# Finer-grained startup: per-chunk Q/K weight and input loads, split first-batch part stores, and the cross-attention value bias moved from the tensor engine to GpSimd

A Trainium2 kernel in raw Bass, reviewed for correctness before it was run.

## The reference

~~~python
import numpy as np
import jax
import jax.numpy as jnp
def _softmax(x, axis=-1):
    return jax.nn.softmax(x, axis=axis)
def _gelu(x):
    return jax.nn.gelu(x, approximate=True)
def _silu(x):
    return jax.nn.silu(x)
def _sigmoid(x):
    return jax.nn.sigmoid(x)
def _layernorm(x, axis=-1, eps=1e-05):
    m = jnp.mean(x, axis=axis, keepdims=True)
    v = jnp.var(x, axis=axis, keepdims=True)
    return (x - m) / jnp.sqrt(v + eps)
def _scatter_add(tgt, idx, src, axis=0):
    return tgt.at[idx].add(src)
def _segment_sum(src, seg, n):
    return jax.ops.segment_sum(src, seg, n)
kernel_name = 'mk_decoder_postln_d1_seqx_r4_7e9924'
def setup_inputs(seed: int=0):
    np.random.seed(seed)
    _w = jnp.asarray
    def _rec_inputs():
        import jax
        import jax.numpy as jnp
        _rk = jax.random.key(seed)
        x = 7.22e-05 + 1 * jax.random.normal(jax.random.fold_in(_rk, 1), (4, 1024, 256), jnp.float32)
        _lenS = 1024 - jax.random.randint(jax.random.fold_in(_rk, 7), (4,), 0, max(1, 1024 // 4) + 1, jnp.int32)
        _lenS2 = 77 - jax.random.randint(jax.random.fold_in(_rk, 8), (4,), 0, max(1, 77 // 4) + 1, jnp.int32)
        _ctx_1024P = jax.random.normal(jax.random.fold_in(_rk, 11), (4, 16, 256), jnp.float32)
        _ctx_1024c = jax.random.dirichlet(jax.random.fold_in(_rk, 511), 0.3 * jnp.ones((16,), jnp.float32), (4, 77))
        _ctx_1024t = jnp.einsum('bsk,bkd->bsd', _ctx_1024c, _ctx_1024P)
        _ctx_1024t = _ctx_1024t * jax.lax.rsqrt(jnp.mean(jnp.square(_ctx_1024t)) + 1e-12) * 0.953939
        ctx_1024 = 4.13588e-05 + 0.999923 * (_ctx_1024t + 0.3 * jax.random.normal(jax.random.fold_in(_rk, 611), (4, 77, 256), jnp.float32))
        return (x, ctx_1024)
    x, ctx_1024 = _rec_inputs()
    def _L0_attn_setup():
        import jax, jax.numpy as jnp
        import numpy as np
        D_MODEL = 256
        NUM_HEADS = 16
        HEAD_DIM = D_MODEL // NUM_HEADS
        key = jax.random.key(seed)
        ks = jax.random.split(key, 5)
        B, S = (1, 1024)
        scale = 0.02
        return {'x': jax.random.normal(ks[0], (B, S, D_MODEL), dtype=jnp.float32), 'w_q': jax.random.normal(ks[1], (D_MODEL, D_MODEL), dtype=jnp.float32) * scale, 'w_k': jax.random.normal(ks[2], (D_MODEL, D_MODEL), dtype=jnp.float32) * scale, 'w_v': jax.random.normal(ks[3], (D_MODEL, D_MODEL), dtype=jnp.float32) * scale, 'w_o': jax.random.normal(ks[4], (D_MODEL, D_MODEL), dtype=jnp.float32) * scale}
    _L0_attn_all = _L0_attn_setup()
    _L0_attn_in = {k: v for k, v in _L0_attn_all.items() if k in ('w_q', 'w_k', 'w_v', 'w_o')}
    del _L0_attn_all
    def _L0_xattn_setup():
        import jax, jax.numpy as jnp
        import numpy as np
        B, S, D = (4, 512, 256)
        KEY_DIM, VALUE_DIM = (256, 256)
        BETA = 1.0 / np.sqrt(D)
        key = jax.random.key(seed)
        ks = jax.random.split(key, 9)
        inv = 1.0 / np.sqrt(D)
        return {'query': jax.random.normal(ks[0], (B, S, D), dtype=jnp.float32), 'key': jax.random.normal(ks[1], (B, S, D), dtype=jnp.float32), 'value': jax.random.normal(ks[2], (B, S, D), dtype=jnp.float32), 'Wq': jax.random.normal(ks[3], (D, KEY_DIM), dtype=jnp.float32) * inv, 'bq': jnp.zeros((KEY_DIM,), dtype=jnp.float32), 'Wk': jax.random.normal(ks[4], (D, KEY_DIM), dtype=jnp.float32) * inv, 'bk': jnp.zeros((KEY_DIM,), dtype=jnp.float32), 'Wv': jax.random.normal(ks[5], (D, VALUE_DIM), dtype=jnp.float32) * inv, 'bv': jnp.zeros((VALUE_DIM,), dtype=jnp.float32)}
    _L0_xattn_all = _L0_xattn_setup()
    _L0_xattn_in = {k: v for k, v in _L0_xattn_all.items() if k in ('Wq', 'bq', 'Wk', 'bk', 'Wv', 'bv')}
    del _L0_xattn_all
    def _L0_ffn_setup():
        import jax, jax.numpy as jnp
        import numpy as np
        B, S, H, F, E, K = (4, 512, 256, 1024, 8, 2)
        key = jax.random.key(seed)
        ks = jax.random.split(key, 4)
        sc = lambda d: 1.0 / np.sqrt(d)
        return {'x': jax.random.normal(ks[0], (B, S, H), jnp.float32), 'gate_w': jax.random.normal(ks[1], (H, E), jnp.float32) * sc(H), 'gate_b': jnp.zeros((E,), jnp.float32), 'w1': jax.random.normal(ks[2], (E, H, F), jnp.float32) * sc(H), 'b1': jnp.zeros((E, F), jnp.float32), 'w2': jax.random.normal(ks[3], (E, F, H), jnp.float32) * sc(F), 'b2': jnp.zeros((E, H), jnp.float32)}
    _L0_ffn_all = _L0_ffn_setup()
    _L0_ffn_in = {k: v for k, v in _L0_ffn_all.items() if k in ('gate_w', 'gate_b', 'w1', 'b1', 'w2', 'b2')}
    del _L0_ffn_all
    return {'x': x, 'ctx_1024': ctx_1024, 'L0_attn_w_q': _L0_attn_in['w_q'], 'L0_attn_w_k': _L0_attn_in['w_k'], 'L0_attn_w_v': _L0_attn_in['w_v'], 'L0_attn_w_o': _L0_attn_in['w_o'], 'L0_xattn_Wq': _L0_xattn_in['Wq'], 'L0_xattn_bq': _L0_xattn_in['bq'], 'L0_xattn_Wk': _L0_xattn_in['Wk'], 'L0_xattn_bk': _L0_xattn_in['bk'], 'L0_xattn_Wv': _L0_xattn_in['Wv'], 'L0_xattn_bv': _L0_xattn_in['bv'], 'L0_ffn_gate_w': _L0_ffn_in['gate_w'], 'L0_ffn_gate_b': _L0_ffn_in['gate_b'], 'L0_ffn_w1': _L0_ffn_in['w1'], 'L0_ffn_b1': _L0_ffn_in['b1'], 'L0_ffn_w2': _L0_ffn_in['w2'], 'L0_ffn_b2': _L0_ffn_in['b2']}
def reference(x, ctx_1024, L0_attn_w_q, L0_attn_w_k, L0_attn_w_v, L0_attn_w_o, L0_xattn_Wq, L0_xattn_bq, L0_xattn_Wk, L0_xattn_bk, L0_xattn_Wv, L0_xattn_bv, L0_ffn_gate_w, L0_ffn_gate_b, L0_ffn_w1, L0_ffn_b1, L0_ffn_w2, L0_ffn_b2):
    import jax
    import jax.numpy as jnp
    def _L0_attn_ref(x, w_q, w_k, w_v, w_o):
        import jax, jax.numpy as jnp
        import numpy as np
        D_MODEL = 256
        NUM_HEADS = 16
        HEAD_DIM = D_MODEL // NUM_HEADS
        B, S, _ = x.shape
        q = x @ w_q.T
        k = x @ w_k.T
        v = x @ w_v.T
        q = q.reshape(B, S, NUM_HEADS, HEAD_DIM)
        k = k.reshape(B, S, NUM_HEADS, HEAD_DIM)
        v = v.reshape(B, S, NUM_HEADS, HEAD_DIM)
        scale = HEAD_DIM ** (-0.5)
        scores = jnp.einsum('bqhd,bkhd->bhqk', q, k) * scale
        weights = jax.nn.softmax(scores, axis=-1)
        out = jnp.einsum('bhqk,bkhd->bqhd', weights, v)
        concat = out.reshape(B, S, D_MODEL)
        return concat @ w_o.T
    def _L0_xattn_ref(query, key, value, Wq, bq, Wk, bk, Wv, bv):
        import jax, jax.numpy as jnp
        import numpy as np
        B, S, D = (4, 512, 256)
        KEY_DIM, VALUE_DIM = (256, 256)
        BETA = 1.0 / np.sqrt(D)
        q = query @ Wq + bq
        k = key @ Wk + bk
        v = value @ Wv + bv
        scores = jnp.einsum('bik,bjk->bij', q, k)
        A = jax.nn.softmax(BETA * scores, axis=-1)
        return jnp.einsum('bij,bjk->bik', A, v)
    def _L0_ffn_ref(x, gate_w, gate_b, w1, b1, w2, b2):
        import jax, jax.numpy as jnp
        import numpy as np
        B, S, H, F, E, K = (4, 512, 256, 1024, 8, 2)
        Bb, Ss, Hh = x.shape
        xf = x.reshape(-1, Hh)
        gate = jax.nn.softmax(xf @ gate_w + gate_b)
        topv, topi = jax.lax.top_k(gate, K)
        topv = topv / topv.sum(-1, keepdims=True)
        combine = (jax.nn.one_hot(topi, gate.shape[-1], dtype=xf.dtype) * topv[..., None]).sum(1)
        def body(acc, p):
            w1e, b1e, w2e, b2e, ce = p
            h = jax.nn.relu(xf @ w1e + b1e)
            y = h @ w2e + b2e
            return (acc + y * ce[:, None], None)
        acc0 = jnp.zeros_like(xf)
        out, _ = jax.lax.scan(body, acc0, (w1, b1, w2, b2, combine.T))
        return out.reshape(Bb, Ss, Hh)
    x = _layernorm(x + _L0_attn_ref(x, L0_attn_w_q, L0_attn_w_k, L0_attn_w_v, L0_attn_w_o), axis=-1)
    x = _layernorm(x + _L0_xattn_ref(x, ctx_1024, ctx_1024, L0_xattn_Wq, L0_xattn_bq, L0_xattn_Wk, L0_xattn_bk, L0_xattn_Wv, L0_xattn_bv), axis=-1)
    x = _layernorm(x + _L0_ffn_ref(x, L0_ffn_gate_w, L0_ffn_gate_b, L0_ffn_w1, L0_ffn_b1, L0_ffn_w2, L0_ffn_b2), axis=-1)
    return x
_drawn_inputs = setup_inputs
def setup_inputs(seed=0):
    import zlib
    import numpy as np
    out = dict(_drawn_inputs(seed))
    spreads = {'L0_xattn_bq': (0.0, 0.1),
     'L0_xattn_bk': (0.0, 0.8),
     'L0_xattn_bv': (0.0, 0.1),
     'L0_ffn_gate_b': (0.0, 0.1),
     'L0_ffn_b1': (0.0, 0.1),
     'L0_ffn_b2': (0.0, 0.1)}
    factors = {'L0_attn_w_q': 8.0, 'L0_attn_w_k': 7.082, 'L0_attn_w_v': 3.494, 'L0_attn_w_o': 4.366}
    for name, (base, spread) in spreads.items():
        noise = np.random.default_rng([zlib.crc32(name.encode()), seed]).standard_normal(out[name].shape)
        drawn = base * np.exp(spread * noise) if base else spread * noise
        out[name] = jnp.asarray(drawn.astype(out[name].dtype))
    for name, factor in factors.items():
        out[name] = (out[name] * factor).astype(out[name].dtype)
    return out
~~~

## The kernel before

This version passed the check below.

Parts that the change does not touch are left out, as marked.

~~~python
from contextlib import ExitStack
import numpy as np
import concourse.bass as bass
from concourse import mybir
F32, BF16 = mybir.dt.float32, mybir.dt.bfloat16
I32, U32 = mybir.dt.int32, mybir.dt.uint32
ALU, ACT, AX = mybir.AluOpType, mybir.ActivationFunctionType, mybir.AxisListType
P = 128
B, S, D = 4, 1024, 256
C = 77
CP = 96
H, HD = 16, 16
NE, F = 8, 1024
KD = D // P
TB = S // P
NT = B * TB
FT = F // P
NH = B * H
EPS = 1e-5
BETA = D ** -0.5
STACK = 6 * HD
FULL = STACK + 3
ROWS_E = B * S + P
FFN_TILES = 2 * NT + NE - 1
SPARE = FFN_TILES - 2 * NT
X_ROWS = NE * ROWS_E + SPARE * P
PAYLOAD = 260
Y_ROWS = B * S + (NE + SPARE) * P
YP_ROWS = 2 * Y_ROWS
PER = H // KD
QC = S // 4
# ... lines 32 to 45 left out
def build_program(nc, x, xT, wqT, wkT, wvT, woT, ctxT, cWqT, cbq, cWk, cbk, cWv, cbv,
# ... lines 47 to 52 left out
    g.xe_dram = nc.dram_tensor("x_by_expert", [X_ROWS, PAYLOAD], F32).ap()
    g.y_dram = nc.dram_tensor("y_parts", [YP_ROWS, D], F32).ap()
    with ExitStack() as st:
        def sb(n, s, d=F32): return st.enter_context(nc.sbuf_tensor(n, s, d))
        def sem(n, **kw): return Ticks(st.enter_context(nc.semaphore(n)), **kw)
# ... lines 58 to 84 left out
def stream(nc, g):
    PAIRS = NH * TB // 2
    HP = TB // 2
    BP = PAIRS // B
    TURN = 8
    TURNS = PAIRS // TURN
    DELAY = TB + 1
    LEAD = 2 * HP
    RING = 4
    HALF = S // 2
    SCALE = float(HD) ** -0.5
    VW = 32
    GROUPS = 8
    WEIGHTS = [*range(KD), *range(2 * KD + 1, 2 * KD + 1 + B), *range(KD, 2 * KD + 1)]
    CONSTANTS = 7
    CROSS_LOADS = 7
    XR = 2
    XS = 4
    TAGS = 6
    ZEROS = -(-YP_ROWS // (SPARE * P))
    PAST = Y_ROWS
    OWN, WEIGHT, OTHER, TOKEN = (slice(D + i, D + i + 1) for i in range(4))
    EARLY = 3 * TB + 1
    SHIFT = 2
    PER_BANK = FT // 2
    MOVED = 2 * (PAIRS - 6)
    LAST_GROUP = NH // PER - 1
    UP_CHUNKS = (range(0, 6), range(6, 12), range(12, KD * FT))
    CHUNKS = (range(0, 3), range(3, 6), range(6, FT))
    GATE = slice(D, D + NE)
    RANK = [slice(D + NE + i * TB * NE, D + NE + (i + 1) * TB * NE) for i in range(2)]
    Q_ROWS, K_ROWS = "lmh", "hml"
    g.w1_loads = NE * KD
    MAIN_PROJ = TURNS - DELAY
    MAIN_GATE = MAIN_PROJ - 1
# ... lines 120 to 132 left out
    def in_pa(n):
        return n >= 2 * (PAIRS - LEAD) + 2
    def group(b, i):
        c, m = (i // 4, i // 2 % 2) if b else (i // 2 % 2, i // 4)
        return c, m, i % 2
    def nth(b, i):
        return (b - 1) * TB + i + 1
    with ExitStack() as st:
        def sb(n, s, d=F32): return st.enter_context(nc.sbuf_tensor(n, s, d))
        def ps(n, s, d=F32): return st.enter_context(nc.psum_tensor(n, s, d))
        def sem(n): return st.enter_context(nc.semaphore(n))
        q_dram = nc.dram_tensor("q_parts", [NH, 3 * HD, S], BF16).ap()
        k_dram = nc.dram_tensor("k_parts", [NH, 3 * HD, S], BF16).ap()
        o_dram = nc.dram_tensor("attention_out", [NH, P, QC], F32).ap()
        m_dram = nc.dram_tensor("minus_maxima", [NH, 32, P], BF16).ap()
        r_dram = nc.dram_tensor("reciprocals", [NH // PER, P, S // HD], F32).ap()
# ... lines 149 to 161 left out
        vs = [spaces[1][:, i * TB * VW:(i + 1) * TB * VW].rearrange("p (t d) -> p t d", t=TB) for i in range(2)]
        o_sb = [spaces[1][:, 512 + i * QC:512 + (i + 1) * QC] for i in range(2)]
        o_rep = spaces[2][:, :]
        w1_room = g.w1_sb[:, :, :, :].rearrange("p e k f -> p (e k f)")
        c_x = w1_room[:, 0:KD * B * C].rearrange("p (k n) -> p k n", k=KD)
        c_w = w1_room[:, 1024:1024 + 3 * KD * D].rearrange("p (i k d) -> p i k d", i=3, k=KD)
        c_k = w1_room[:, 3072:3072 + KD * B * C].rearrange("p (k n) -> p k n", k=KD)
        c_bk = sb("c_bk", [P, KD])
        c_bq = sb("c_bq", [P, KD])
        c_bv = w1_room[0:1, 3840:3840 + D]
        fold = sb("fold", [P, B, KD, C])
        fold_b = sb("fold_b", [P, B * C])
        cv = sb("cv", [CP, B, D])
        o_sums = [sb(f"o_sums{i}", [P, S // HD]) for i in range(2)]
        neg = [sb(f"neg{i}", [P, TB]) for i in range(2)]
        left = sb("left", [P, TB])
        neg_parts = [sb(f"neg_parts{i}", [P, 32], BF16) for i in range(2)]
        neg_turned = [sb(f"neg_turned{i}", [P, 32], BF16) for i in range(2)]
        x0 = g.flat[:, 0:KD * S].rearrange("p (k s) -> p k s", k=KD)
# ... lines 181 to 240 left out
        def ex_of(n):
            return last_ex[n % 4] if n >= MOVED else ex[:, n % 4]
        def proj_bank(j):
            return (pb[0] if j == MAIN_PROJ else px)[:, 0:D]
        def rep_bank(half):
            return (px, pb[1])[half]
        pH = [pa[i][:, :].rearrange("p (f t) -> p f t", f=FT) for i in range(2)]
        pX = [bank[:, 0:D].rearrange("p (k t) -> p k t", k=KD) for bank in (px, px, po)]
        pY = [pb[i][:, 0:D] for i in range(2)]
        w_in, v_in, x_in, x_next = [sem(f"w_in_{n}") for n in "qk"], sem("v_in"), [sem(f"x_in{c}") for c in range(2)], sem("x_next")
        const_in, cross_in = sem("const_in"), sem("cross_in")
        first_out = [[sem(f"first_out_{n}{m}") for n in "qk"] for m in range(KD)]
        parts_out = [sem(f"parts_out_{n}") for n in "qk"]
        loaded = [sem(f"loaded{i}") for i in range(RING)]
        neg_stored = [sem(f"neg_stored{i}") for i in range(2)]
        rows_in = [sem(f"rows_in{i}") for i in range(RING)]
        o_stored = [sem(f"o_stored{i}") for i in range(2)]
        o_back, sums_back = ([sem(f"{n}{i}") for i in range(2)] for n in ("o_back", "sums_back"))
        recs_stored, reps_in = sem("recs_stored"), sem("reps_in")
        x1_in = [sem(f"x1_in{i}") for i in range(XR)]
        zeros_in, spare_in, pads_in = sem("zeros_in"), sem("spare_in"), sem("pads_in")
        first_rows, second_rows = ([sem(f"{n}{i}") for i in range(B)] for n in ("first_rows", "second_rows"))
        first_made, first_h, first_rest, first_m, first_l, first_v = (
            sem(f"first_{n}") for n in ("made", "h", "rest", "m", "l", "v"))
        qk_made, v_made, h_done, v_done, rest_done, m_done, l_done = (
            sem(n) for n in ("qk_made", "v_made", "h_done", "v_done", "rest_done", "m_done", "l_done"))
        weights_mm, weights_made = sem("weights_mm"), sem("weights_made")
        a_done, max_done, b_done, e_done, pv_done = (sem(n) for n in ("a_done", "max_done", "b_done", "e_done", "pv_done"))
        v_ready, neg_split, neg_t, o_out = sem("v_ready"), sem("neg_split"), sem("neg_t"), sem("o_out")
        rec_made, scaled = sem("rec_made"), sem("scaled")
        last_back, last_rec, last_rep, last_scaled = (sem(f"last_{n}") for n in ("back", "rec", "rep", "scaled"))
        picks_made = sem("picks_made")
        projected, turned_1, scored, p_turned, crossed, turned_2, gated, ranked = (
            sem(n) for n in ("projected", "turned_1", "scored", "p_turned", "crossed", "turned_2", "gated", "ranked"))
        b_copied, soft_done, p_copied, c_copied, gap_exped = (
            sem(n) for n in ("b_copied", "soft_done", "p_copied", "c_copied", "gap_exped"))
# ... lines 277 to 283 left out
        ROUTE = ["top_f", "hot_0", "hot_1", "both", "gap", "count_0", "count", "rank", "base", "run", "pos", "region",
# ... lines 285 to 287 left out
        TABLE = ["full_i", "shift", "tiles", "cum", "past", "expert", "weighted", "before", "row", "rows_128", "row_at",
# ... lines 289 to 296 left out
        b2_in = sem("b2_in")
        settled_pool, settled_act = sem("settled_pool"), sem("settled_act")
        x3_in, out_rows = sem("x3_in"), sem("out_rows")
        c_both, c_sum, c_stat, c_aggr, c_var, c_rstd_done, c_normed = (
            sem(n) for n in ("c_both", "c_sum", "c_stat", "c_aggr", "c_var", "c_rstd_done", "c_normed"))
        def load_w2(eng, e, f=slice(0, FT)):
            eng.dma_start(g.w2_sb[:, e, f], g.w2[e][:, f]).then_inc(g.w2_in.sem, 16)
        def load_first_x(eng, c, k):
            eng.dma_start(x0[:, k, c * HALF:(c + 1) * HALF], g.xT[k * P:(k + 1) * P, c * HALF:(c + 1) * HALF]
                          ).then_inc(x_in[c], 16)
        def load_w_qk(eng, which):
            eng.dma_start(w_qk[:, which], (g.wqT, g.wkT)[which].rearrange("(k p) n -> p k n", p=P)).then_inc(w_in[which], 16)
        W2_LOADS = NE + 1
        halves = [slice(i * FT // 2, (i + 1) * FT // 2) for i in range(2)]
        def number(eng, tile, which):
            top_row = X_ROWS - P if which == 0 else NE - 1
            return eng.value_load(g.table[0:1, which, tile:tile + 1], min_val=0, max_val=top_row)
        def wide(ap, tile_last, n):
            return (ap.rearrange("p (o e) -> p o e", o=1) if tile_last else ap.rearrange("p (t o) -> p t o", o=1)
                    ).to_broadcast([P, n, NE])
        SET_UP = RING + 7
# ... lines 318 to 335 left out
            if s >= 4 and j is not None:
                return ((b_copied, j + 1), (soft_done, j + 1), (p_copied, j + 1), (mixed, j + 1))[s - 4]
            return None
        with nc.Block() as block:
            @block.sync
            def _(sp):
                def store_group(b, i):
                    c, m, which = group(b, i)
                    dram, rows = ((q_dram, Q_ROWS), (k_dram, K_ROWS))[which]
                    if b == 0:
                        sp.wait_ge(first_l, i + 1)
                        source, landed = first_part[i], first_out[m][which]
                    else:
                        n = nth(b, i)
                        sp.wait_ge(l_done, n)
                        if n > 2:
                            sp.wait_ge(parts_out[which], 48 * ((n - 1) // 2))
                        source, landed = part[:, which], parts_out[which]
                    head = b * H + m * PER
                    for r, name in enumerate(rows):
                        sp.dma_start(dram[head:head + PER, HD * r:HD * (r + 1), c * HALF:(c + 1) * HALF],
                                     source[:, "hml".index(name), :]).then_inc(landed, 16)
                def load(i):
                    b, m = divmod(i // PER, KD)
                    if i >= RING:
                        sp.wait_ge(b_done, 2 * TB * (i - RING + 1))
                        settle(sp, g.settled_dma)
                    if i % PER == 0:
                        for which in range(2):
                            if b == 0:
                                sp.wait_ge(first_out[m][which], 96)
                            else:
                                sp.wait_ge(parts_out[which], 48 * (4 * (b - 1) + 3 + m))
                    at = 0
                    for n in (3, 2, 1):
                        rows = slice(at, at + HD * n)
                        sp.dma_start(qs[i % RING][rows, :], q_dram[i, HD * (3 - n):3 * HD]).then_inc(loaded[i % RING], 16)
                        sp.dma_start(ks[i % RING][rows, :], k_dram[i, 0:HD * n]).then_inc(loaded[i % RING], 16)
                        at += HD * n
                def store_neg(i):
                    sp.wait_ge(neg_t, i + 1)
                    sp.dma_start(m_dram[i].rearrange("c (q r) -> q c r", q=4),
# ... lines 378 to 385 left out
                def load_out(i):
# ... lines 387 to 389 left out
                    if i == 0:
                        sp.wait_ge(first_made, GROUPS + TB)
                    if i == H:
                        sp.wait_ge(spare_in, 16)
# ... lines 394 to 402 left out
                    if n == LAST_GROUP:
# ... lines 404 to 407 left out
                        if i == NH - 1:
                            sp.dma_start(o_last[4 * h:4 * h + 4, :], by_dim[HD]).then_inc(last_back, 16)
                    else:
                        sp.dma_start(o_sums[n % 2][HD * h:HD * (h + 1), :], by_dim[HD].rearrange("j (x q) -> j x q", x=4)
# ... lines 412 to 415 left out
                def load_reps(n):
# ... lines 417 to 420 left out
                    by_head = r_dram[n].rearrange("(h c) q -> h (c q)", h=PER).rearrange("h (o s) -> h o s", o=1)
                    sp.dma_start(o_rep[:, :], by_head.to_broadcast([PER, HD, S])).then_inc(reps_in, 16)
                def load_x(n):
                    b, c = n // 2 + 1, n % 2
                    if n:
                        sp.wait_ge(v_made, 4 * n)
                        settle(sp, g.settled_dma)
                    for k in range(KD):
                        sp.dma_start(xs[:, k, :], g.xT[k * P:(k + 1) * P, b * S + c * HALF:b * S + (c + 1) * HALF]
                                     ).then_inc(x_next, 16)
                def load_x1(j):
                    if j >= XR:
                        sp.wait_ge(mixed, j - XR + 1)
                        settle(sp, g.settled_dma)
                    sp.dma_start(x1[:, j % XR, :], g.x[j * P:(j + 1) * P, :]).then_inc(x1_in[j % XR], 16)
                def load_w1(n):
                    if n == 0:
                        sp.wait_ge(weights_made, len(WEIGHTS))
                        settle(sp, g.settled_dma)
                    sp.dma_start(g.w1_sb[:, n // KD, n % KD, :], g.w1[n // KD, n % KD * P:(n % KD + 1) * P, :]
                                 ).then_inc(g.w1_in.sem, 16)
                def load_xg(tile):
                    row = number(sp, tile, 0)
                    if tile >= XS:
                        sp.wait_ge(kept, tile - XS + 1)
                        sp.wait_ge(turned_x, tile - XS + 1)
                        sp.wait_ge(c_both, tile - XS + 1)
                        settle(sp, g.settled_dma)
                    sp.dma_start(xg[tile % XS][:, :], g.xe_dram[bass.ds(row, P), :]).then_inc(xg_in[tile % XS], 16)
                load_w_qk(sp, 0)
                for c in range(2):
                    load_first_x(sp, c, 0)
                sp.dma_start(w_v[:, :, :], g.wvT.rearrange("(k p) n -> p k n", p=P)).then_inc(v_in, 16)
                for i in range(4):
                    store_group(0, i)
                load(0)
                load(1)
                for i in range(4, GROUPS):
                    store_group(0, i)
                load(2)
                load_x(0)
                store_neg(0)
                load_rows(0)
                for i in range(NH):
                    turn, late_half = divmod(i, 2)
                    n, s = divmod(i, PER)
                    if i + 3 < NH:
                        load(i + 3)
                    if late_half and turn % 4 == 3 and (c := turn // 4 + 1) < 2 * (B - 1):
                        load_x(c)
                    if i + 1 < NH:
# ... lines 472 to 495 left out
                    if n and s == 1:
                        if n == 1:
                            for m in range(KD):
                                for which in range(2):
                                    sp.wait_ge(first_out[m][which], 96)
                        load_reps(n - 1)
                    if i:
# ... lines 503 to 523 left out
                    if i == H + g.w1_loads:
                        sp.dma_start(b2_sb[:, :, :].rearrange("p e d -> p (e d)"),
                                     g.b2.rearrange("(a e) d -> a (e d)", a=1).to_broadcast([P, NE * D])).then_inc(b2_in, 16)
                    if i == NH - 4:
                        for b in range(2):
                            sp.wait_ge(second_rows[b], 16 * TB)
                        sp.wait_ge(table_1, len(TABLE))
                        sp.wait_ge(scored, 2 * TB)
                        for tile in range(XS):
                            load_xg(tile)
                    if i == 3 * H + 3:
                        for which in range(2):
                            sp.wait_ge(parts_out[which], 48 * 4 * (B - 1))
                        sp.wait_ge(v_ready, 3 * H)
                        sp.wait_ge(v_done, TB * (B - 1))
# ... lines 539 to 544 left out
                for tile in range(FFN_TILES):
# ... lines 546 to 548 left out
                    if 0 < tile <= FFN_TILES - XS:
                        if tile - 1 + XS == EARLY:
                            sp.wait_ge(table_2, len(TABLE_2))
                            for b in range(2, B):
                                sp.wait_ge(second_rows[b], 16 * TB)
# ... lines 554 to 557 left out
                        if e == 0:
                            sp.wait_ge(pads_set, 1)
                            sp.wait_ge(pads_at, 1)
                        row = sp.value_load(pad_i[0:1, e:e + 1], min_val=0, max_val=X_ROWS - P)
                        sp.dma_start(g.xe_dram[bass.ds(row, P), :], pad_rows[e]).then_inc(pads_in, 16)
                sp.wait_ge(out_rows, 16 * FFN_TILES)
            @block.gpsimd
            def _(pool):
                one = g.ones[:, :]
                for c in range(2):
                    pool.wait_ge(x_in[c], 16 * KD)
                pool.dma_start(c_x[:, :, :], g.ctxT.rearrange("(k p) n -> p k n", p=P)).then_inc(cross_in, 16)
                for i, w in enumerate((g.cWk, g.cWqT, g.cWv)):
                    pool.dma_start(c_w[:, i], w.rearrange("(k p) n -> p k n", p=P)).then_inc(cross_in, 16)
                pool.dma_start(c_bk[:, :], g.cbk).then_inc(cross_in, 16)
                pool.dma_start(c_bq[:, :], g.cbq).then_inc(cross_in, 16)
                pool.dma_start(c_bv[:, :], g.cbv.rearrange("(a n) -> a n", a=1)).then_inc(cross_in, 16)
                pool.wait_ge(set_up, SET_UP)
                def values(i):
                    b = i // H
                    if i >= 2:
                        pool.wait_ge(pv_done, HP * (i - 1))
                    if i == 0:
                        pool.wait_ge(first_v, TB)
                    elif i % H == 0:
                        pool.wait_ge(v_done, TB * b)
# ... lines 584 to 598 left out
                def lower_parts(b, i):
                    which = i % 2
                    n = nth(b, i)
                    pool.wait_ge(rest_done, n)
                    pool.tensor_copy(part[:, which, 1, :], rest[:, n % 2, :]).then_inc(m_done, 1)
                    pool.wait_ge(m_done, n)
                    pool.tensor_tensor(part[:, which, 2, :], rest[:, n % 2, :], part[:, which, 1, :], ALU.subtract
                                       ).then_inc(l_done, 1)
                def scale_heads(n):
                    b, k = divmod(n, KD)
                    pool.wait_ge(o_back[n % 2], 16 * PER * (n // 2 + 1))
                    pool.wait_ge(reps_in, 16 * (n + 1))
                    pool.tensor_tensor(g.attn_t[:, b % 2, k, :], g.attn_t[:, b % 2, k, :], o_rep[:, :], ALU.mult
# ... lines 612 to 650 left out
                pool.dma_start(g.gate_sb[:, :, :], g.gate_w.rearrange("(k p) n -> p k n", p=P)).then_inc(const_in, 16)
                pool.dma_start(g.gate_b_sb[:, :], g.gate_b.rearrange("(a n) -> a n", a=1).to_broadcast([P, NE])).then_inc(const_in, 16)
                pool.dma_start(g.woT_sb[:, :, :], g.woT.rearrange("(k p) n -> p k n", p=P)).then_inc(const_in, 16)
                pool.dma_start(g.b1_sb[:, :], g.b1T).then_inc(const_in, 16)
                split(0)
                for p in range(PAIRS):
                    i, quarter = divmod(p, HP)
                    turn, s = divmod(p, TURN)
                    j, before = tile_of(p)
                    b = next_batch(p)
                    if s == 0 and before is not None:
                        spread_2(before)
                    if quarter == 0 and i + 1 < NH:
                        split(i + 1)
                        values(i + 1)
                    if s == 1 and b:
                        lower_parts(b, turn % TB)
                    if s == 3 and j is not None:
                        spread_1(j)
                    n, r = divmod(p, HP * PER)
                    if n and r == TURN:
                        scale_heads(n - 1)
                    done, since = divmod(turn - DELAY, TB)
                    done -= 1
                    if done >= 0 and s in (2, 3, 5, 6):
# ... lines 676 to 749 left out
            def _(pe):
                def whole(out, lhsT, rhs, start, stop):
                    return pe.matmul(out, lhsT, rhs, start=start, stop=stop)
                def quarters(out, lhsT, rhs, start, stop):
# ... lines 754 to 766 left out
                def cross_weights(n, k):
                    i, bank = WEIGHTS[n], banks[n % 2]
                    if k == 0:
                        if n == 0:
                            pe.wait_ge(cross_in, 16 * CROSS_LOADS)
                        if n < 2:
                            pe.wait_ge(first_v, 5 + n)
                        else:
                            pe.wait_ge(weights_made, n - 1)
                        if i == KD:
                            pe.wait_ge(weights_made, KD)
                    first, last = k == 0, k == KD - 1
                    if i < KD:
                        mm = whole(bank[:, 0:B * C], c_w[:, 0, k, i * P:(i + 1) * P], c_x[:, k, :], first, last)
                    elif i < 2 * KD:
                        mm = whole(bank[:, 0:B * C], c_w[:, 1, k, (i - KD) * P:(i - KD + 1) * P], c_k[:, k, :], first, last)
                    elif i == 2 * KD:
                        mm = whole(bank[0:1, 0:B * C], c_bq[:, k:k + 1], c_k[:, k, :], first, last)
                    else:
                        b = i - 2 * KD - 1
                        mm = whole(bank[0:C, 0:D], c_x[:, k, b * C:(b + 1) * C], c_w[:, 2, k, :], first, False)
                        if last:
                            mm = whole(bank[0:C, 0:D], g.ones[0:1, 0:C], c_bv[:, :], False, True)
                    if last:
                        mm.then_inc(weights_mm, 1)
                def proj(j):
                    b, t = divmod(j, TB)
                    if j == 0:
                        pe.wait_ge(const_in, 16 * CONSTANTS)
                    if j > MAIN_PROJ:
                        pe.wait_ge(last_scaled, 2)
                    else:
                        pe.wait_ge(scaled, KD * (b + 1))
                    product = quarters if j <= MAIN_PROJ else whole
                    for k in range(KD):
                        mm = product(proj_bank(j), g.attn_t[:, b % 2, k, t * P:(t + 1) * P], g.woT_sb[:, k, :], k == 0, k == KD - 1)
                    mm.then_inc(projected, 1)
                def turn_1(j):
                    pe.wait_ge(norm_1_done, j + 1)
                    for k in range(KD):
                        mm = pe.transpose(px[:, k * P:(k + 1) * P], x1[:, j % XR, k * P:(k + 1) * P], g.ident[:, :])
                    mm.then_inc(turned_1, 1)
                def score(j):
                    pe.wait_ge(b_copied, j + 1)
# ... lines 811 to 813 left out
                    product = quarters if j < MAIN_PROJ else whole
                    for k in range(KD):
                        product(out, turned_b[:, k, :], fold[:, b, k, :], k == 0, False)
                    product(out, g.ones[:, :], fold_b[:, cols], False, True).then_inc(scored, 1)
                def turn_p(j):
                    pe.wait_ge(soft_done, j + 1)
                    pe.transpose(px[0:CP, 0:P], pr[:, :], g.ident[:, :]).then_inc(p_turned, 1)
                def cross(j):
                    pe.wait_ge(p_copied, j + 1)
                    product = quarters if j < MAIN_PROJ else whole
                    product(px[:, 0:D], prT[:, :], cv[:, j // TB, :], True, True).then_inc(crossed, 1)
                def turn_2(j):
                    b, t = divmod(j, TB)
                    pe.wait_ge(norm_2_done, j + 1)
                    for k in range(KD):
                        mm = pe.transpose(px[:, k * P:(k + 1) * P], pay[b % 2][:, t, k * P:(k + 1) * P],
                                          g.ident[:, :])
                    mm.then_inc(turned_2, 1)
                def gate(j):
                    pe.wait_ge(c_copied, j + 1)
                    product = quarters if j < MAIN_GATE else whole
                    for k in range(KD):
                        mm = product(px[:, GATE], turned_c[:, k, :], g.gate_sb[:, k, :], k == 0, k == KD - 1)
                    mm.then_inc(gated, 1)
                def ranks(b):
                    pe.wait_ge(route, routed(b, "both"))
                    flat = both[:, :, :].rearrange("p t e -> p (t e)")
                    product = quarters if b < B - 2 else whole
                    product(px[:, RANK[0]], g.below[:, :], flat, True, True)
                    product(px[:, RANK[1]], g.ones[:, :], flat, True, True).then_inc(ranked, 1)
                def turn_x(tile):
                    pe.wait_ge(xg_in[tile % XS], 16 * (tile // XS + 1))
# ... lines 846 to 849 left out
                    for k in range(KD):
                        mm = pe.transpose(pX[min(tile, 2)][:, k, :], xg[tile % XS][:, k * P:(k + 1) * P], g.ident[:, :])
                    mm.then_inc(turned_x, 1)
                def side(p):
                    turn, s = divmod(p, TURN)
# ... lines 855 to 863 left out
                    elif s == 0:
                        c, m, which = group(b, turn % TB)
                        pe.wait_ge(x_next, 32 * (2 * (b - 1) + c + 1))
                        project_qk(quarters, px, xs, slice(0, HALF), m, which).then_inc(qk_made, 1)
                    elif s == 1:
                        turn_2(before)
# ... lines 870 to 885 left out
                def score_max(n):
# ... lines 887 to 891 left out
                    for half in range(2):
                        mm = quarters(pa[n % 2][:, half * HALF:(half + 1) * HALF],
                                      qs[i % RING][0:STACK, t * P:(t + 1) * P],
                                      ks[i % RING][0:STACK, half * HALF:(half + 1) * HALF], True, True)
                    mm.then_inc(a_done, 1)
                def score_exp(n, half):
                    i, t = divmod(n, TB)
# ... lines 899 to 905 left out
                    quarters(score_bank(n, half), ks[i % RING][:, t * P:(t + 1) * P],
                             qs[i % RING][:, half * HALF:(half + 1) * HALF], True, True).then_inc(b_done, 1)
                def sums(n):
                    i, t = divmod(n, TB)
# ... lines 910 to 912 left out
                            pe.wait_ge(o_out, i)
                    pe.wait_ge(e_done, 2 * n + 2)
                    for j in range(4):
                        mm = pe.matmul(po[32 * j:32 * j + VW, 0:QC], vs[i % 2][:, t, :],
                                       ex_of(n)[:, j * QC:(j + 1) * QC], start=t == 0, stop=t == TB - 1,
                                       tile_position=(0, 32 * j))
                    if n % 2:
                        mm.then_inc(pv_done, 1)
                pe.wait_ge(set_up, 1)
                for _ in range(12):
                    whole(banks[1][:, 0:P], g.ones[:, :], g.ones[:, :], True, True)
                pe.wait_ge(x_in[0], 16 * KD)
                for i in range(GROUPS):
                    c, m, which = group(0, i)
                    if i < 2:
                        pe.wait_ge(w_in[which], 16)
                    if i == 2:
                        pe.wait_ge(x_in[1], 16 * KD)
                    if i >= 4:
                        pe.wait_ge(first_rest, i - 3)
                    project_qk(whole, banks[i % 4], x0, slice(c * HALF, (c + 1) * HALF), m, which).then_inc(first_made, 1)
                pe.wait_ge(v_in, 16)
                for t in range(TB):
                    if t < 4:
                        pe.wait_ge(first_rest, t + 5)
                    else:
                        pe.wait_ge(first_v, t - 3)
                    project_v(whole, banks[t % 4], x0, t * P).then_inc(first_made, 1)
                for k in range(KD):
                    cross_weights(0, k)
# ... lines 943 to 948 left out
                pe.wait_ge(first_v, TB)
                pe.wait_ge(weights_made, len(WEIGHTS))
                for p in range(PAIRS):
                    score_exp(2 * p, 0)
# ... lines 953 to 966 left out
                def up(tile, chunk):
# ... lines 968 to 971 left out
                    for i in chunk:
# ... lines 973 to 978 left out
                        if f == FT - 1:
                            mm.then_inc((half_done, up_done)[k], 1)
                def down(tile, chunk, e):
                    if chunk[0] == 0:
# ... lines 983 to 991 left out
                    if chunk[-1] == FT - 1:
                        mm.then_inc(down_done, 1)
                def last_reps():
                    pe.wait_ge(picks_made, 4)
# ... lines 996 to 1052 left out
            def _(act):
# ... lines 1054 to 1090 left out
                def high_part(b, i):
# ... lines 1092 to 1094 left out
                    if n > 2:
                        act.wait_ge(parts_out[which], 48 * ((n - 1) // 2))
                    else:
                        act.wait_ge(first_out[0][which], 96)
                    act.copy(part[:, which, 0, :], px[:, :]).then_inc(h_done, 1)
                def copy_1(j):
                    act.wait_ge(turned_1, j + 1)
# ... lines 1102 to 1129 left out
                def behind(p):
# ... lines 1131 to 1139 left out
                    elif s == 3 and b:
                        i = turn % TB
                        act.wait_ge(v_made, nth(b, i))
                        if i == 0 and b >= 2:
                            act.wait_ge(v_ready, H * (b - 1))
                        take_v(px, b, i, v_done)
                    elif s == 4 and j is not None:
                        copy_1(j)
                    elif s == 6 and j is not None:
                        copy_p(j)
                    if s == 5 and j is not None:
                        soft(j)
                    done, since = divmod(turn - DELAY, TB)
                    if s == 7 and since == 0 and done >= 1:
                        gap_exp(done - 1)
                load_first_x(act, 0, 1)
                load_w_qk(act, 1)
                load_first_x(act, 1, 1)
                for i in range(GROUPS):
                    first_high(i)
                    if i:
                        first_middle(i - 1)
                first_middle(GROUPS - 1)
                for t in range(TB):
                    act.wait_ge(first_made, GROUPS + t + 1)
                    take_v(banks[t % 4], 0, t, first_v)
                act.wait_ge(set_up, SET_UP)
                for n in range(len(WEIGHTS)):
                    take_weights(n)
                for m in range(KD):
                    for which in range(2):
                        act.wait_ge(first_out[m][which], 96)
                for p in range(PAIRS):
                    exponentials(2 * p)
# ... lines 1174 to 1181 left out
                def relu(tile):
# ... lines 1183 to 1189 left out
                    ins.then_inc(relu_done, 1)
                act.wait_ge(table_1, len(TABLE))
                act.wait_ge(const_in, 16 * CONSTANTS)
                relu(0)
                for i in range(2):
                    act.wait_ge(o_stored[i], 16 * NH // 2)
                for tile in range(FFN_TILES):
# ... lines 1197 to 1199 left out
                    if tile == EARLY - 1:
                        act.wait_ge(table_2, len(TABLE_2))
                    if tile + 1 < FFN_TILES:
                        relu(tile + 1)
# ... lines 1204 to 1215 left out
            def _(dve):
                def first_remainder(i):
                    dve.wait_ge(first_h, i + 1)
                    if i >= 2:
                        dve.wait_ge(first_l, i - 1)
                    dve.tensor_tensor(rest[:, i % 2, :], banks[i % 4][:, :], first_part[i][:, 0, :], ALU.subtract
                                      ).then_inc(first_rest, 1)
                def first_low(i):
                    dve.wait_ge(first_m, i + 1)
                    dve.tensor_tensor(first_part[i][:, 2, :], rest[:, i % 2, :], first_part[i][:, 1, :], ALU.subtract
                                      ).then_inc(first_l, 1)
# ... lines 1227 to 1683 left out
def kernel(**inputs):
# ... lines 1685 to 1713 left out
    given = {n: nc.dram_tensor(n, v.shape, mybir.dt.from_np(v.dtype), kind="ExternalInput").ap()
             for n, v in arrays.items()}
    out = nc.dram_tensor("out", (Y_ROWS, D), F32, kind="ExternalOutput").ap()
# ... lines 1717 to 1720 left out
~~~

## The change

The change shortens the kernel's start. Q and K weights now arrive per 128-row chunk, so the first two projections can begin on chunk 0 while chunk 1 is still in flight, and each high, middle and low part of the first batch is stored as soon as it exists. The next batch's input load and the first row-maximum store move ahead in the SP queue. The cross-attention value bias is broadcast to 77 partitions by its load and added once by GpSimd to all four batches of `cv`, replacing four K=1 matmuls; a new semaphore `cv_made` guards its readers and the later reuse of its memory.

~~~diff
--- before.py
+++ after.py
@@ -167,9 +167,9 @@
         c_w = w1_room[:, 1024:1024 + 3 * KD * D].rearrange("p (i k d) -> p i k d", i=3, k=KD)
         c_k = w1_room[:, 3072:3072 + KD * B * C].rearrange("p (k n) -> p k n", k=KD)
         c_bk = sb("c_bk", [P, KD])
         c_bq = sb("c_bq", [P, KD])
-        c_bv = w1_room[0:1, 3840:3840 + D]
+        c_bv = w1_room[0:C, 3840:3840 + D]
         fold = sb("fold", [P, B, KD, C])
         fold_b = sb("fold_b", [P, B * C])
         cv = sb("cv", [CP, B, D])
         o_sums = [sb(f"o_sums{i}", [P, S // HD]) for i in range(2)]
@@ -246,9 +246,10 @@
             return (px, pb[1])[half]
         pH = [pa[i][:, :].rearrange("p (f t) -> p f t", f=FT) for i in range(2)]
         pX = [bank[:, 0:D].rearrange("p (k t) -> p k t", k=KD) for bank in (px, px, po)]
         pY = [pb[i][:, 0:D] for i in range(2)]
-        w_in, v_in, x_in, x_next = [sem(f"w_in_{n}") for n in "qk"], sem("v_in"), [sem(f"x_in{c}") for c in range(2)], sem("x_next")
+        q_in, k_in = ([sem(f"{n}_in{k}") for k in range(KD)] for n in "qk")
+        v_in, x_late, x_next = sem("v_in"), sem("x_late"), sem("x_next")
         const_in, cross_in = sem("const_in"), sem("cross_in")
         first_out = [[sem(f"first_out_{n}{m}") for n in "qk"] for m in range(KD)]
         parts_out = [sem(f"parts_out_{n}") for n in "qk"]
         loaded = [sem(f"loaded{i}") for i in range(RING)]
@@ -263,9 +264,9 @@
         first_made, first_h, first_rest, first_m, first_l, first_v = (
             sem(f"first_{n}") for n in ("made", "h", "rest", "m", "l", "v"))
         qk_made, v_made, h_done, v_done, rest_done, m_done, l_done = (
             sem(n) for n in ("qk_made", "v_made", "h_done", "v_done", "rest_done", "m_done", "l_done"))
-        weights_mm, weights_made = sem("weights_mm"), sem("weights_made")
+        weights_mm, weights_made, cv_made = sem("weights_mm"), sem("weights_made"), sem("cv_made")
         a_done, max_done, b_done, e_done, pv_done = (sem(n) for n in ("a_done", "max_done", "b_done", "e_done", "pv_done"))
         v_ready, neg_split, neg_t, o_out = sem("v_ready"), sem("neg_split"), sem("neg_t"), sem("o_out")
         rec_made, scaled = sem("rec_made"), sem("scaled")
         last_back, last_rec, last_rep, last_scaled = (sem(f"last_{n}") for n in ("back", "rec", "rep", "scaled"))
@@ -302,11 +303,11 @@
         def load_w2(eng, e, f=slice(0, FT)):
             eng.dma_start(g.w2_sb[:, e, f], g.w2[e][:, f]).then_inc(g.w2_in.sem, 16)
         def load_first_x(eng, c, k):
             eng.dma_start(x0[:, k, c * HALF:(c + 1) * HALF], g.xT[k * P:(k + 1) * P, c * HALF:(c + 1) * HALF]
-                          ).then_inc(x_in[c], 16)
-        def load_w_qk(eng, which):
-            eng.dma_start(w_qk[:, which], (g.wqT, g.wkT)[which].rearrange("(k p) n -> p k n", p=P)).then_inc(w_in[which], 16)
+                          ).then_inc(x_late if c else q_in[k], 16)
+        def load_w_qk(eng, which, k):
+            eng.dma_start(w_qk[:, which, k], (g.wqT, g.wkT)[which][k * P:(k + 1) * P, :]).then_inc((q_in, k_in)[which][k], 16)
         W2_LOADS = NE + 1
         halves = [slice(i * FT // 2, (i + 1) * FT // 2) for i in range(2)]
         def number(eng, tile, which):
             top_row = X_ROWS - P if which == 0 else NE - 1
@@ -341,21 +342,24 @@
             def _(sp):
                 def store_group(b, i):
                     c, m, which = group(b, i)
                     dram, rows = ((q_dram, Q_ROWS), (k_dram, K_ROWS))[which]
-                    if b == 0:
-                        sp.wait_ge(first_l, i + 1)
-                        source, landed = first_part[i], first_out[m][which]
-                    else:
-                        n = nth(b, i)
-                        sp.wait_ge(l_done, n)
-                        if n > 2:
-                            sp.wait_ge(parts_out[which], 48 * ((n - 1) // 2))
-                        source, landed = part[:, which], parts_out[which]
+                    n = nth(b, i)
+                    sp.wait_ge(l_done, n)
+                    if n > 2:
+                        sp.wait_ge(parts_out[which], 48 * ((n - 1) // 2))
+                    source, landed = part[:, which], parts_out[which]
                     head = b * H + m * PER
                     for r, name in enumerate(rows):
                         sp.dma_start(dram[head:head + PER, HD * r:HD * (r + 1), c * HALF:(c + 1) * HALF],
                                      source[:, "hml".index(name), :]).then_inc(landed, 16)
+                def store_first(i, name):
+                    c, m, which = group(0, i)
+                    dram, rows = ((q_dram, Q_ROWS), (k_dram, K_ROWS))[which]
+                    sp.wait_ge({"h": first_h, "m": first_m, "l": first_l}[name], i + 1)
+                    r = rows.index(name)
+                    sp.dma_start(dram[m * PER:(m + 1) * PER, HD * r:HD * (r + 1), c * HALF:(c + 1) * HALF],
+                                 first_part[i][:, "hml".index(name), :]).then_inc(first_out[m][which], 16)
                 def load(i):
                     b, m = divmod(i // PER, KD)
                     if i >= RING:
                         sp.wait_ge(b_done, 2 * TB * (i - RING + 1))
@@ -435,8 +439,9 @@
                     sp.dma_start(x1[:, j % XR, :], g.x[j * P:(j + 1) * P, :]).then_inc(x1_in[j % XR], 16)
                 def load_w1(n):
                     if n == 0:
                         sp.wait_ge(weights_made, len(WEIGHTS))
+                        sp.wait_ge(cv_made, 1)
                         settle(sp, g.settled_dma)
                     sp.dma_start(g.w1_sb[:, n // KD, n % KD, :], g.w1[n // KD, n % KD * P:(n % KD + 1) * P, :]
                                  ).then_inc(g.w1_in.sem, 16)
                 def load_xg(tile):
@@ -446,21 +451,28 @@
                         sp.wait_ge(turned_x, tile - XS + 1)
                         sp.wait_ge(c_both, tile - XS + 1)
                         settle(sp, g.settled_dma)
                     sp.dma_start(xg[tile % XS][:, :], g.xe_dram[bass.ds(row, P), :]).then_inc(xg_in[tile % XS], 16)
-                load_w_qk(sp, 0)
-                for c in range(2):
-                    load_first_x(sp, c, 0)
+                for k in range(KD):
+                    for which in range(2):
+                        load_w_qk(sp, which, k)
+                load_first_x(sp, 1, 0)
                 sp.dma_start(w_v[:, :, :], g.wvT.rearrange("(k p) n -> p k n", p=P)).then_inc(v_in, 16)
                 for i in range(4):
-                    store_group(0, i)
+                    store_first(i, "h")
+                    if i:
+                        store_first(i - 1, "m")
+                        store_first(i - 1, "l")
+                for name in "ml":
+                    store_first(3, name)
                 load(0)
                 load(1)
+                load_x(0)
                 for i in range(4, GROUPS):
-                    store_group(0, i)
+                    for name in "hml":
+                        store_first(i, name)
+                store_neg(0)
                 load(2)
-                load_x(0)
-                store_neg(0)
                 load_rows(0)
                 for i in range(NH):
                     turn, late_half = divmod(i, 2)
                     n, s = divmod(i, PER)
@@ -563,16 +575,16 @@
                 sp.wait_ge(out_rows, 16 * FFN_TILES)
             @block.gpsimd
             def _(pool):
                 one = g.ones[:, :]
-                for c in range(2):
-                    pool.wait_ge(x_in[c], 16 * KD)
+                pool.wait_ge(q_in[KD - 1], 32)
+                pool.wait_ge(x_late, 32)
                 pool.dma_start(c_x[:, :, :], g.ctxT.rearrange("(k p) n -> p k n", p=P)).then_inc(cross_in, 16)
                 for i, w in enumerate((g.cWk, g.cWqT, g.cWv)):
                     pool.dma_start(c_w[:, i], w.rearrange("(k p) n -> p k n", p=P)).then_inc(cross_in, 16)
                 pool.dma_start(c_bk[:, :], g.cbk).then_inc(cross_in, 16)
                 pool.dma_start(c_bq[:, :], g.cbq).then_inc(cross_in, 16)
-                pool.dma_start(c_bv[:, :], g.cbv.rearrange("(a n) -> a n", a=1)).then_inc(cross_in, 16)
+                pool.dma_start(c_bv[:, :], g.cbv.rearrange("(a n) -> a n", a=1).to_broadcast([C, D])).then_inc(cross_in, 16)
                 pool.wait_ge(set_up, SET_UP)
                 def values(i):
                     b = i // H
                     if i >= 2:
@@ -662,8 +674,12 @@
                         spread_2(before)
                     if quarter == 0 and i + 1 < NH:
                         split(i + 1)
                         values(i + 1)
+                    if p == 0:
+                        pool.wait_ge(weights_made, len(WEIGHTS))
+                        pool.tensor_tensor(cv[0:C, :, :], cv[0:C, :, :],
+                                           c_bv.rearrange("p (o d) -> p o d", o=1).to_broadcast([C, B, D]), ALU.add).then_inc(cv_made, 1)
                     if s == 1 and b:
                         lower_parts(b, turn % TB)
                     if s == 3 and j is not None:
                         spread_1(j)
@@ -783,11 +799,9 @@
                     elif i == 2 * KD:
                         mm = whole(bank[0:1, 0:B * C], c_bq[:, k:k + 1], c_k[:, k, :], first, last)
                     else:
                         b = i - 2 * KD - 1
-                        mm = whole(bank[0:C, 0:D], c_x[:, k, b * C:(b + 1) * C], c_w[:, 2, k, :], first, False)
-                        if last:
-                            mm = whole(bank[0:C, 0:D], g.ones[0:1, 0:C], c_bv[:, :], False, True)
+                        mm = whole(bank[0:C, 0:D], c_x[:, k, b * C:(b + 1) * C], c_w[:, 2, k, :], first, last)
                     if last:
                         mm.then_inc(weights_mm, 1)
                 def proj(j):
                     b, t = divmod(j, TB)
@@ -819,8 +833,10 @@
                     pe.wait_ge(soft_done, j + 1)
                     pe.transpose(px[0:CP, 0:P], pr[:, :], g.ident[:, :]).then_inc(p_turned, 1)
                 def cross(j):
                     pe.wait_ge(p_copied, j + 1)
+                    if j == 0:
+                        pe.wait_ge(cv_made, 1)
                     product = quarters if j < MAIN_PROJ else whole
                     product(px[:, 0:D], prT[:, :], cv[:, j // TB, :], True, True).then_inc(crossed, 1)
                 def turn_2(j):
                     b, t = divmod(j, TB)
@@ -918,17 +934,23 @@
                                        tile_position=(0, 32 * j))
                     if n % 2:
                         mm.then_inc(pv_done, 1)
                 pe.wait_ge(set_up, 1)
-                for _ in range(12):
-                    whole(banks[1][:, 0:P], g.ones[:, :], g.ones[:, :], True, True)
-                pe.wait_ge(x_in[0], 16 * KD)
-                for i in range(GROUPS):
+                for _ in range(8):
+                    whole(banks[3][:, 0:P], g.ones[:, :], g.ones[:, :], True, True)
+                for k in range(KD):
+                    for i in range(2):
+                        c, m, which = group(0, i)
+                        pe.wait_ge(q_in[k], 32)
+                        if which:
+                            pe.wait_ge(k_in[k], 16)
+                        mm = whole(banks[i][:, :], w_qk[:, which, k, m * P:(m + 1) * P], x0[:, k, c * HALF:(c + 1) * HALF],
+                                   k == 0, k == KD - 1)
+                        if k == KD - 1:
+                            mm.then_inc(first_made, 1)
+                pe.wait_ge(x_late, 32)
+                for i in range(2, GROUPS):
                     c, m, which = group(0, i)
-                    if i < 2:
-                        pe.wait_ge(w_in[which], 16)
-                    if i == 2:
-                        pe.wait_ge(x_in[1], 16 * KD)
                     if i >= 4:
                         pe.wait_ge(first_rest, i - 3)
                     project_qk(whole, banks[i % 4], x0, slice(c * HALF, (c + 1) * HALF), m, which).then_inc(first_made, 1)
                 pe.wait_ge(v_in, 16)
@@ -1151,10 +1173,10 @@
                         soft(j)
                     done, since = divmod(turn - DELAY, TB)
                     if s == 7 and since == 0 and done >= 1:
                         gap_exp(done - 1)
-                load_first_x(act, 0, 1)
-                load_w_qk(act, 1)
+                for k in range(KD):
+                    load_first_x(act, 0, k)
                 load_first_x(act, 1, 1)
                 for i in range(GROUPS):
                     first_high(i)
                     if i:
~~~

## The check

The check is the build for the chip, then a run in the instruction-level simulator with its race detector on. The run must end, and the outputs must be finite and agree with the reference within bounds. The ways it can end:

A. it passes
B. a data race: two accesses to the same memory (SBUF, PSUM or DRAM) that nothing orders, a PSUM bank conflict among them
C. a semaphore race: a wait that different increments can meet, or an increment or clear that is not ordered with a wait and can change what the wait sees
D. deadlock or hang: instructions wait on each other for ever, whether the build finds the cycle, the simulator stops, or the run times out
E. NaN or inf turns up in an output or on the way
F. wrong values: finite, but they differ from the reference by more than the check allows
G. a read of memory that was never written or still holds another tile's data, or an access out of bounds
H. the build refuses the kernel: no space, an operand or instruction that the hardware rules do not allow, or a check of the builder such as low-precision accumulation
I. the chip stops the program with an error

## The review, before the run

**In-place bias add on `cv`.** ACT writes `cv` in `take_weights`, Pool now updates it, and PE reads it in `cross`.
- Pool waits `weights_made` for all 9 entries of `WEIGHTS`, so the four ACT copies are complete.
- PE waits `cv_made` at `j == 0`; later tiles follow in PE order.
- The add covers `cv[0:C]` only, so the padding rows 77..95 are untouched.
- It runs once, under `if p == 0`.

**`c_bv`.** It occupies columns 3840..4095 of `w1_room` on 77 partitions. `c_k` ends at 3072+616=3688 and `c_w` at 2560, so nothing overlaps.
- Pool never waits `cross_in` itself. PE waits `16 * CROSS_LOADS` = 112 before `cross_weights(0, 0)`, and the chain `weights_mm`, ACT, `weights_made` carries that order to Pool. There are still seven loads.
- `load_w1(3)` overwrites these columns. `load_w1(0)` now waits `cv_made` on the same SP stream, which closes the write-after-read.
- The load's `.to_broadcast([C, D])` matches the `gate_b` load, and the operand's `.to_broadcast([C, B, D])` matches `wide`. Both SBUF inputs start at partition 0.

**Pool deadlock.** At `p == 0` Pool waits for the ninth weight product after `split(0)`, `split(1)` and `values(1)`. PE needs `score_max` for heads 0 and 1 plus `cross_weights` to get there. None of the visible steps needs Pool work that comes after the wait. PE and ACT both finish this stage before their own pair loops.

**Load semaphores.**
- `q_in[k]` gets 16 from SP (Q chunk) and 16 from ACT (`x0` half 0); every wait is for 32.
- `k_in[k]` gets 16 and is waited at 16.
- `x_late` gets 16 each from SP and ACT; PE and Pool wait 32.
- The Trainium skill's "DMA: Bandwidth & Descriptors" says only the full count shows the data landed; each wait here is for the full total.
- All four `x0` quarters and all four weight chunks are issued exactly once.

**Interleaved first projections.** `group(0, 0)` and `group(0, 1)` are c=0, m=0, Q and K. They accumulate in `banks[0]` and `banks[1]`. The skill's "PSUM — Partial Sum Buffer" limits the start flag's clearing to one bank, so the two open groups do not disturb each other. `first_made` still totals 2+6+8=16, matching `GROUPS + TB`, and rises in group order. Warmup in `banks[3]` is overwritten by group 3 with a fresh start on the same engine.

**Split stores.** Each `first_out[m][which]` receives two halves times three parts times 16 = 96, as every wait expects. `first_h`, `first_m` and `first_l` rise in group order, and each covers exactly the slice stored. DMA reads of slice 0 overlap ACT writes of slice 1, but the bytes are disjoint. `load(0)` needs groups 0..3, all issued before it.

**SP reordering.** This deserves the least trust, because part of the code is not shown.
- `load_x(0)` now precedes the stores of groups 4..7. If `xs` shared memory with something retired only by the eighth `first_l`, this would race. `first_part[4..7]` is excluded, since the old order did not wait for those stores to land either. `rest` is excluded, since later batches use it alongside `xs`.
- `store_neg(0)` now blocks SP before `load(2)`. `LEAD` is 8 pairs, 16 row tiles, so the score-maximum prologue covers heads 0 and 1, and `load(0)` and `load(1)` are already out. Head 2 is first needed in the pair loop, after `load_rows(0)`. No cycle appears.

**Names and numerics.** All shown uses of `x_in` and `w_in` are replaced; a use in an omitted line would stop the build. There is a net gain of two semaphores. The fp32 add replaces an fp32 ones-times-bias product, so values barely move.

Chances: A 87%, B 4%, C 1%, D 3%, E 0.5%, F 1.5%, G 1%, H 1.5%, I 0.5%.

Forecast: A.

## The result

The version passed the check. It also gave the right result on a Trainium2 chip.

## Why

**Bias add on `cv`.** Pool now stands between the copies into `cv` and PE's reads of it, and each handover has a semaphore.
- Pool issues `pool.wait_ge(weights_made, len(WEIGHTS))` before its add. `WEIGHTS` has 2 + 4 + 3 = 9 entries, and the four `cv` products are entries 2 to 5, so all four lie inside the count.
- The add ends in `.then_inc(cv_made, 1)`, and PE issues `pe.wait_ge(cv_made, 1)` in `cross` at `j == 0`. Later tiles follow on the same engine.
- That wait states the order directly. `proj` also waits for `scaled`, which by its name and place Pool's later `scale_heads` raises, so a longer chain may order the two as well. A variant without the wait was not run.

**Reuse of the memory of `c_bv`.** It holds columns 3840 to 4095 of `w1_room`, and each W1 load fills 1024 columns, so load number 3 overwrites it.
- Before the change PE was the last reader of `c_bv`, and `weights_made` covered PE. Now Pool reads it after `weights_made`, so that count no longer covers the last read.
- `sp.wait_ge(cv_made, 1)` at `n == 0` in `load_w1` closes the gap. Leaving it out would have left the W1 write to rely on whatever longer chain through later Pool work the lines left out may give (not run).

**Shape of the bias.** Pool adds lane by lane, so the bias must sit on all 77 partitions. The tile became `w1_room[0:C, 3840:3840 + D]`, and its load gained `.to_broadcast([C, D])`. The `stop` argument of the second value product became `last`, because the bias product that used to close the group is gone.

**Pool's new wait.** In Pool's order it stands in the first trip of the pair loop, after `split(1)` and `values(1)`. The work it waits for stands before the pair loops of PE and ACT: PE has `pe.wait_ge(weights_made, len(WEIGHTS))` just ahead of its own, and ACT runs every `take_weights` ahead of its own. No Pool step shown after the wait is needed for it, and the run ended.

**Load counts.** `q_in[k]` receives 16 for the Q chunk and 16 for the first half of `x0`, and is waited at 32. `k_in[k]` receives 16 and is waited at 16. `x_late` receives two increments of 16 and is waited at 32. A wait at 16 on `q_in[k]` could have been met by either transfer, or by a mixture of both.

**Interleaved projections.** Groups 0 and 1 are open together, but in `banks[0]` and `banks[1]`. Each output is 512 fp32 columns, a whole bank, so the start of one cannot clear the other's accumulation state. `first_made` rises 2 + 6 + 8 = 16 times, equal to `GROUPS + TB`.

**Split stores.** Each part now waits for its own producer, through `{"h": first_h, "m": first_m, "l": first_l}[name]`. Each `first_out[m][which]` still collects 2 halves × 3 parts × 16 = 96, and `load(0)` stands after all stores of groups 0 to 3.

**SP order.** `load_x(0)` now goes out before SP has seen `first_l` for groups 4 to 7. The old order did not wait for the stores of those groups to land either, so an overlap with `first_part[4..7]` would already have raced. `store_neg(0)` now stands before `load(2)`, while heads 0 and 1 are already issued.

**Not settled.** The result shows that the check found no race and that the run ended. The body of `take_weights`, the allocation of `xs` and the producers of `neg_t` are in lines left out, so those steps rest on the pass. No time is shown, so whether the start became shorter is unknown.

## On a chip

Two DMAs share one semaphore on `q_in[k]` and on `x_late`, and their partial completions can interleave on the chip. The Trainium skill's page "DMA: Bandwidth & Descriptors" says that an intermediate count does not tell which bytes have landed, and on these two semaphores the code waits only for full totals. A right result on a Trainium2 chip is reported, but one reported result does not cover every interleaving.

## The review in hindsight

The forecast was right. The deciding step was to follow the bias past its new reader: the review found that `load_w1(3)` overwrites `c_bv` and that "`load_w1(0)` now waits `cv_made` on the same SP stream". It then counted `q_in`, `k_in`, `x_late`, `first_made` and `first_out` to their waited totals, and argued part of the SP reordering from what the old order had already left unordered.

One step rests on lines not shown: it says that the order runs through "`weights_mm`, ACT, `weights_made`" to Pool. The ACT side of that chain is in lines left out, so it was an inference from the semaphore names and the place of `take_weights`. The pass is consistent with it.

## What to carry to other kernels

When a read moves from one engine to another, look for every later writer of that memory and check that it now waits for the new reader, as `load_w1` does with `cv_made`. When loads are split or share a semaphore, count the increments again and wait only for a count that no different increments, and no mixture of them, can meet: for loads that nothing orders among themselves, their full total. When a single-queue order changes, list which waits the moved instruction used to stand behind, and ask which of them it relied on.
